# A change to a kernel

A Trainium2 kernel in Tile. Each change is traced through the code before it is run; then its result is given, and at the end why.

## The inputs

From the reference program:

~~~python
kernel_name = 'mk_flamingo_gated_d2_seqx_r8_10b4d6'
~~~

The reference program's inputs, by name, type and shape:

~~~text
x: float32 [4, 256, 256]
ctx_1024: float32 [4, 1601, 128]
mask_BxS2_bf1: bool [4, 1601]
g_xattn: float32 [2]
g_ffn: float32 [2]
L0_xattn_Wq: float32 [256, 256]
L0_xattn_bq: float32 [256]
L0_xattn_Wk: float32 [128, 256]
L0_xattn_bk: float32 [256]
L0_xattn_Wv: float32 [128, 256]
L0_xattn_bv: float32 [256]
L0_xattn_Wkv_dca: float32 [128, 512]
L0_xattn_bkv_dca: float32 [512]
L0_xattn_qn_w: float32 [16]
L0_xattn_qn_b: float32 [16]
L0_xattn_kn_w: float32 [16]
L0_xattn_kn_b: float32 [16]
L0_xattn_kn_dca_w: float32 [16]
L0_xattn_kn_dca_b: float32 [16]
L0_xattn_Wo: float32 [256, 256]
L0_xattn_bo: float32 [256]
L0_ffn_sw1: float32 [128, 256]
L0_ffn_swg: float32 [128, 256]
L0_ffn_sw2: float32 [256, 128]
L0_ffn_rw1: float32 [16, 128, 64]
L0_ffn_rwg: float32 [16, 128, 64]
L0_ffn_rw2: float32 [16, 64, 128]
L0_ffn_Wg: float32 [16, 256]
L0_ffn_Wdown: float32 [64, 256]
L0_ffn_Wup: float32 [256, 64]
L0_ffn_biases: float32 [16]
L1_xattn_Wq: float32 [256, 2048]
L1_xattn_Wk: float32 [128, 1024]
L1_xattn_Wv: float32 [128, 1024]
L1_xattn_Wo: float32 [2048, 256]
L1_ffn_W_up: float32 [1024, 256]
L1_ffn_W_gate: float32 [1024, 256]
L1_ffn_W_down: float32 [256, 1024]
~~~

## The kernel

This version passes the check below. Parts that the changes do not touch are left out, as marked.

~~~python
import math
from contextlib import ExitStack
import concourse.bass as bass
import concourse.tile as tile
from concourse import mybir
from concourse._compat import with_exitstack
from concourse.masks import make_identity
F32 = mybir.dt.float32
BF16 = mybir.dt.bfloat16
I32 = mybir.dt.int32
U8 = mybir.dt.uint8
AF = mybir.ActivationFunctionType
ALU = mybir.AluOpType
AX = mybir.AxisListType
PSUM = bass.MemoryType.PSUM
# ... lines 16 to 18 left out
P = 128
B, S, D = 4, 256, 256
NT = B * S // P
# ... lines 22 to 26 left out
NKT = (S2 + P - 1) // P
TAIL = S2 % P
TMAIN = TAIL - DCA
H = 16
# ... lines 31 to 46 left out
def tile_gated_cross_blocks(ctx: ExitStack, tc: tile.TileContext, a: dict, out: bass.AP):
    nc = tc.nc
    base = ctx.enter_context(tc.tile_pool(name="base", bufs=1))
# ... lines 50 to 52 left out
    for t in range(NT):
        xs.append(base.tile([P, D], F32, name=f"x{t}"))
    def load_x(t):
        nc.sync.dma_start(out=xs[t], in_=a["x"][t * P : (t + 1) * P, :])
    xnT = [base.tile([P, DC, S], F32, name=f"xnT{b}") for b in range(B)]
    ident = base.tile([P, P], F32, name="ident")
    make_identity(nc, ident)
    ident_bf = base.tile([P, P], BF16, name="ident_bf")
    nc.vector.tensor_copy(ident_bf, ident)
    ones = base.tile([P, P], F32, name="ones")
    nc.gpsimd.memset(ones, 1.0)
    nhalf = base.tile([P, 4 * H], F32, name="nhalf")
    nc.gpsimd.memset(nhalf, -0.5)
    gate = base.tile([P, 4], F32, name="gate")
    def load_gates():
        for i, n in enumerate(("g_xattn", "g_ffn")):
# ... lines 69 to 81 left out
    def layernorm_T(b, pst, tag="ps_t"):
        for _ in layernorm_steps(b, pst, tag):
            pass
    def layernorm_steps(b, pst, tag="ps_t"):
        mv = small.tile([P, QT, 2], F32, name="ln_mv")
        for i in range(QT):
            st = small.tile([P, 6], F32, name="ln_st")
            nc.vector.bn_stats(st, xs[b * QT + i])
            nc.vector.bn_aggr(mv[:, i, :], st)
        rstd = small.tile([P, QT], F32, name="ln_rstd")
        nc.vector.tensor_scalar_add(rstd, mv[:, :, 1], 1e-5)
        nc.gpsimd.tensor_tensor(rstd, rstd, nhalf[:, :QT], ALU.pow)
        yield
        xns = [lnp.tile([P, D], F32, name="xn") for i in range(QT)]
        for i, xn in enumerate(xns):
            nc.vector.tensor_scalar(
                xn, xs[b * QT + i], mv[:, i, 0:1], rstd[:, i : i + 1], ALU.subtract, ALU.mult
            )
        yield
        for i, xn in enumerate(xns):
            pt = pst.tile([P, 512], F32, name=tag)
            for c in range(DC):
                nc.tensor.transpose(pt[:, c * P : (c + 1) * P], xn[:, c * P : (c + 1) * P], ident)
            nc.scalar.copy(
                xnT[b][:, :, i * P : (i + 1) * P],
                pt[:, : DC * P].rearrange("p (c t) -> p c t", c=DC),
            )
            yield
# ... lines 110 to 117 left out
    def load_feed_forward(space):
        at = 0
        def carve(rows, *shape):
            nonlocal at
            n = math.prod(shape)
            t = space[:rows, at : at + n]
            at += n
            names = "xyz"[: len(shape)]
            return t if len(shape) == 1 else t.rearrange(
                f"p ({' '.join(names)}) -> p {' '.join(names)}", **dict(zip(names, shape))
# ... lines 128 to 134 left out
        for i, n in enumerate(("rw1T", "rwgT")):
# ... lines 136 to 149 left out
    def select_steps():
        nc.gpsimd.memset(fw["sel"], 0.0)
        yield
        for k in range(PARTS):
            nc.gpsimd.affine_select(
                out=fw["sel"], in_=fw["sel"], pattern=[[-1, E], [0, P]], compare_op=ALU.not_equal, fill=1.0, base=-k * E,
# ... lines 156 to 158 left out
    NS, HS, RW, W, NP = H // 4, 4, 64, 32, 3
    VW = HD0 + 1
    KPAD = NKT * P
# ... lines 162 to 164 left out
    with ExitStack() as ph:
# ... lines 166 to 168 left out
        hp = ph.enter_context(tc.tile_pool(name="l0h", bufs=2))
        qp = ph.enter_context(tc.tile_pool(name="l0q", bufs=2))
        ps_s = ph.enter_context(tc.tile_pool(name="l0ps_s", bufs=3, space=PSUM))
        ps_o = ph.enter_context(tc.tile_pool(name="l0ps_o", bufs=1, space=PSUM))
        ps_m = ph.enter_context(tc.tile_pool(name="l0ps_m", bufs=1, space=PSUM))
        groups = [[0, 1, 2], [3, 4, 5], [6, 7, 8], [9, 10, 11], [12]]
        GN = 3
        def load_group(b, gi):
            k0 = groups[gi][0] * P
            n = min(GN * P, NMAIN - k0)
            t = fix.tile([P, GN * P], F32, name="ctxg", bufs=4)
            nc.sync.dma_start(out=t[:, :n], in_=a["ctxT"][:, b, k0 : k0 + n])
            return t
        wkv = wp.tile([P, 2 * D], F32, name="wkv")
        bkv = wp.tile([P, 2 * D], F32, name="bkv")
        nc.sync.dma_start(out=wkv[:, :D], in_=a["L0_xattn_Wk"])
        nc.sync.dma_start(out=wkv[:, D:], in_=a["L0_xattn_Wv"])
        fetched = {(0, 0): load_group(0, 0)}
        for t in range(QT):
            load_x(t)
        nc.sync.dma_start(out=bkv[:, :D], in_=a["L0_xattn_bk"].partition_broadcast(P))
        nc.sync.dma_start(out=bkv[:, D:], in_=a["L0_xattn_bv"].partition_broadcast(P))
        fetched[0, 1] = load_group(0, 1)
        wq = load(wp, "wq0", [P, DC, D], a["L0_xattn_Wq"].rearrange("(c p) n -> p c n", p=P))
        bq = bcast_row(wp, "L0_xattn_bq", D)
        fetched.update({(0, gi): load_group(0, gi) for gi in range(2, 4)})
        hn = {n: bcast_row(wp, f"L0_xattn_{n}", HD0) for n in ("qn_w", "qn_b", "kn_w", "kn_b", "kn_dca_w", "kn_dca_b")}
        early = ph.enter_context(ExitStack())
        lp = early.enter_context(tc.tile_pool(name="l0last", bufs=1))
        NB = B * DCA
        cd = lp.tile([P, NB], F32, name="cd")
        nc.sync.dma_start(out=cd.rearrange("p (b k) -> p b k", b=B), in_=a["ctxT"][:, :, NMAIN:])
        wdca = load(lp, "wdca", [P, 2 * D], a["Wkv_dca"])
        bdca = bcast_row(lp, "bkv_dca", 2 * D)
        load_gates()
        wo = load(wp, "wo0", [P, DC, D], a["L0_xattn_Wo"].rearrange("(c p) n -> p c n", p=P))
        bo = bcast_row(wp, "L0_xattn_bo", D)
        for t in range(QT, NT):
            load_x(t)
        kTs = [t.bitcast(BF16).rearrange("p (c k) -> p c k", c=H // 2) for t in kTs_f]
        vps = [fix.tile([P, NKT, H * VW + W - VW], F32, name=f"vp{i}") for i in range(2)]
        kps = [fix.tile([P, GN, H, RW], BF16, name=f"kp{i}") for i in range(2)]
        kp_last = fix.tile([P, 1, H, RW], BF16, name="kp_last")
        qps = [fix.tile([P, NP, QT, HS, RW], BF16, name=f"qp{i}") for i in range(2)]
        nc.gpsimd.memset(kp_last, 0.0)
        for t, n in ((kps[0], P), (kps[1], P), (kp_last, TMAIN)):
            nc.gpsimd.memset(t[:n, :, :, NP * HD0 :], 0.0)
            nc.gpsimd.memset(t[:n, :, :, NP * HD0 : NP * HD0 + 1], 1.0)
        for t in qps:
            nc.gpsimd.memset(t[:, :, :, :, NP * HD0 :].rearrange("p n i h e -> p (n i h) e"), 0.0)
        def center(t3):
            g = t3.shape[1]
            sm = small.tile([P, 2 * H], F32, name="cen", bufs=2)
            nc.vector.reduce_sum(sm[:, :g], t3, axis=AX.X)
            nc.vector.tensor_scalar_mul(sm[:, :g], sm[:, :g], 1.0 / HD0)
            nc.vector.tensor_tensor(t3, t3, bc_last(sm[:, :g], HD0), ALU.subtract)
        for t in (wkv, bkv):
            center(t.rearrange("p (h e) -> p h e", e=2 * HD0)[:, :, :HD0])
        def zero_padding():
            for t in vps:
                nc.gpsimd.memset(t[:, : NKT - 1, H * VW :], 0.0)
                nc.gpsimd.memset(t[:, NKT - 1], 0.0)
                ones_col = t[:, :, : H * VW].rearrange("p t (h e) -> p t h e", e=VW)[:, :, :, HD0]
                nc.gpsimd.memset(ones_col[:, : NKT - 1], 1.0)
                nc.gpsimd.memset(ones_col[:TMAIN, NKT - 1], 1.0)
            nc.gpsimd.memset(kTs[0][:, :, NMAIN:], 0.0)
        def split(dsts, src, eng, first_eng=None):
            def first():
                nc.scalar.copy(dsts[0], src)
                (first_eng or eng).tensor_tensor(src, src, dsts[0], ALU.subtract)
            def second():
# ... lines 240 to 254 stand in the diff
            def square():
                nc.scalar.activation(sq[:n, :g], src, AF.Square)
# ... lines 257 to 263 stand in the diff
        bmask = wp.tile([P, HG], F32, name="bmask")
        kdb = [wp.tile([P, DC, HG, DCA], F32, name=f"kdb{b}") for b in range(B)]
        vdb = [wp.tile([P, DC, HG, HD0], F32, name=f"vdb{b}") for b in range(B)]
        def prepare_last():
            nc.gpsimd.memset(bmask, 1.0)
            nc.gpsimd.affine_select(
                out=bmask, in_=bmask, pattern=[[-HD0, HG]], compare_op=ALU.is_ge, fill=0.0, base=0, channel_multiplier=1
            )
            nc.gpsimd.affine_select(
                out=bmask, in_=bmask, pattern=[[HD0, HG]], compare_op=ALU.is_ge, fill=0.0, base=HD0 - 1, channel_multiplier=-1
            )
            rep = lp.tile([NB, B, HG, DCA], F32, name="rep", bufs=1)
            for b in range(B):
                nc.gpsimd.tensor_copy(
                    rep[:, b], ident[:NB, b * DCA : (b + 1) * DCA].unsqueeze(1).to_broadcast([NB, HG, DCA])
                )
            pm = ps_m.tile([P, 512], F32, name="ps_m")
            nc.tensor.matmul(pm[:NB], lhsT=cd, rhs=wdca, start=True, stop=True)
            kd = lp.tile([P, H, HD0], F32, name="kd", bufs=1)
            vd = lp.tile([P, H, HD0], F32, name="vd", bufs=1)
            ph3, bd3, bm3 = (x.rearrange("p (h e) -> p h e", e=2 * HD0) for x in (pm[:NB], bdca[:NB], bkv[:NB]))
            nc.vector.tensor_tensor(kd[:NB], ph3[:, :, :HD0], bd3[:, :, :HD0], ALU.add)
            nc.vector.tensor_tensor(vd[:NB], ph3[:, :, HD0:], bd3[:, :, HD0:], ALU.add)
            nc.gpsimd.tensor_tensor(vd[:NB], vd[:NB], bm3[:, :, HD0:], ALU.add)
            center_n = small.tile([P, H], F32, name="cen_d", bufs=1)
            nc.vector.reduce_sum(center_n[:NB], kd[:NB], axis=AX.X)
            nc.vector.tensor_scalar_mul(center_n[:NB], center_n[:NB], 1.0 / HD0)
            nc.vector.tensor_tensor(kd[:NB], kd[:NB], bc_last(center_n[:NB], HD0), ALU.subtract)
            sqd = lp.tile([P, H, HD0], F32, name="sqd", bufs=1)
            nc.scalar.activation(sqd[:NB], kd[:NB], AF.Square)
            nc.vector.reduce_sum(v0[:NB, (NKT + QT) * H :], sqd[:NB], axis=AX.X)
            yield
            nc.gpsimd.tensor_tensor(kd[:NB], kd[:NB], bc_last(v0[:NB, (NKT + QT) * H :], HD0), ALU.mult)
            nc.gpsimd.tensor_tensor(kd[:NB], kd[:NB], bc_mid(hn["kn_dca_w"][:NB], H), ALU.mult)
            nc.gpsimd.tensor_tensor(kd[:NB], kd[:NB], bc_mid(hn["kn_dca_b"][:NB], H), ALU.add)
            yield
            pt = ps_m.tile([P, 512], F32, name="ps_m")
            for c in range(DC):
                nc.tensor.transpose(
                    pt[:, c * NB : (c + 1) * NB],
                    kd[:NB, c * HG : (c + 1) * HG, :].rearrange("p h d -> p (h d)"),
                    ident[:NB, :NB],
                )
            kdT = lp.tile([P, DC, NB], F32, name="kdT", bufs=1)
            nc.scalar.copy(kdT.rearrange("p c t -> p (c t)"), pt[:, : DC * NB])
            for b in range(B):
                for c in range(DC):
                    nc.gpsimd.tensor_tensor(
                        kdb[b][:, c], bc_mid(kdT[:, c, b * DCA : (b + 1) * DCA], HG), bc_last(bmask, DCA), ALU.mult
                    )
            yield
            for b in range(0, B, 2):
                pv = ps_m.tile([P, 512], F32, name="ps_m")
                for k in range(2):
                    nc.tensor.matmul(
                        pv[:, k * D : (k + 1) * D],
                        lhsT=rep[:, b + k].rearrange("p h k -> p (h k)"),
                        rhs=vd[:NB].rearrange("p h d -> p (h d)"),
                        start=True,
                        stop=True,
                    )
                for k in range(2):
                    for c in range(DC):
                        nc.vector.tensor_tensor(
                            vdb[b + k][:, c],
                            pv[:, k * D + c * P : k * D + (c + 1) * P].rearrange("p (h d) -> p h d", d=HD0),
                            bc_last(bmask, HD0),
                            ALU.mult,
                        )
                yield
        def key_project(b, gi, ctxg, kns, i):
            t = groups[gi][i]
            n = P if t < NKT - 1 else TMAIN
            if i == 0:
                kns[gi] = hp.tile([P, GN * H, HD0], F32, name="kn")
            pm = ps_m.tile([P, 512], F32, name="ps_m")
            nc.tensor.matmul(pm[:n], lhsT=ctxg[:, i * P : i * P + n], rhs=wkv, start=True, stop=True)
            p3, b3 = (x.rearrange("p (h e) -> p h e", e=2 * HD0) for x in (pm[:n], bkv[:n]))
            nc.vector.tensor_tensor(kns[gi][:n, i * H : (i + 1) * H], p3[:, :, :HD0], b3[:, :, :HD0], ALU.add)
            nc.scalar.copy(
                vps[b % 2][:n, t, : H * VW].rearrange("p (h e) -> p h e", e=VW)[:, :, :HD0], p3[:, :, HD0:]
            )
        def first_pair(t0, kn):
            pm = ps_s.tile([P, 2, 512], F32, name="ps_s")
            m, n = (2, P) if t0 < NKT - 1 else (1, TMAIN)
            for k in range(m):
                gi, i = divmod(t0 + k, GN)
                nc.tensor.matmul(
                    pm[:n, k], lhsT=fetched[0, gi][:, i * P : i * P + n], rhs=wkv, start=True, stop=True
# ... lines 353 to 355 left out
            nc.vector.tensor_tensor(
# ... lines 357 to 359 left out
                ALU.add,
# ... lines 361 to 364 left out
        def parts_of(gi):
            return kp_last if gi == len(groups) - 1 else kps[gi % 2]
        def key_parts(gi, kns):
            g = groups[gi]
            n = P if g[0] < NKT - 1 else TMAIN
            src = kns[gi][:n, : len(g) * H]
            kf = parts_of(gi)[:n, : len(g)].rearrange("p i h e -> p (i h) e")
# ... lines 372 to 374 left out
        def key_turn(b, gi):
            for i, t in enumerate(groups[gi]):
                n = P if t < NKT - 1 else (TMAIN + 15) // 16 * 16
                nc.sync.dma_start_transpose(
                    out=kTs[b % 2][:, :, t * P : t * P + n],
                    in_=parts_of(gi)[:n, i].rearrange("p h e -> p (h e)"),
                )
# ... lines 382 to 385 left out
        def query_project(b, i):
            pm = ps_m.tile([P, 512], F32, name="ps_m")
            for c in range(DC):
                nc.tensor.matmul(
                    pm[:, :D], lhsT=xnT[b][:, c, i * P : (i + 1) * P], rhs=wq[:, c, :], start=c == 0, stop=c == DC - 1
                )
            nc.vector.tensor_tensor(qraw[:, i].rearrange("p h d -> p (h d)"), pm[:, :D], bq, ALU.add)
        def query_parts(b):
            q3 = qraw.rearrange("p i h d -> p (i h) d")
            kb = hp.tile([P, GN * H, HD0], F32, name="kb", bufs=1)[:, : QT * H]
            def affine():
                nc.vector.tensor_tensor(q3, q3, bc_mid(hn["qn_w"], QT * H), ALU.mult)
                nc.vector.tensor_tensor(q3, q3, bc_mid(hn["qn_b"], QT * H), ALU.add)
            def fold():
                nc.vector.tensor_tensor(kb, q3, bc_mid(hn["kn_b"], QT * H), ALU.mult)
                nc.vector.reduce_sum(qcs[b % 2].rearrange("p i h -> p (i h)"), kb, axis=AX.X)
                nc.vector.tensor_tensor(kb, q3, bc_mid(hn["kn_w"], QT * H), ALU.mult)
            return (
                scale_heads(q3, P, QT * H)
                + [affine, fold]
                + split([qns[b % 2][:, j].rearrange("p i h e -> p (i h) e") for j in range(NP)], kb, nc.vector)
            )
        def last_tokens(b):
            qn = qraw
            for i in range(QT):
                pt = ps_m.tile([P, 512], F32, name="ps_m")
# ... lines 412 to 418 left out
                pm = ps_m.tile([P, 512], F32, name="ps_m")
# ... lines 420 to 438 left out
                nc.vector.tensor_tensor(pd, pd, bc_last(sm, DCA), ALU.mult)
                yield
                pt = ps_m.tile([P, 512], F32, name="ps_m")
# ... lines 442 to 448 left out
                pm = ps_m.tile([P, 512], F32, name="ps_m")
# ... lines 450 to 459 left out
        def stage_queries(b, s):
            qt = qps[s % 2]
            nc.gpsimd.memset(qt[:, :, :, :, NP * HD0].rearrange("p n i h -> p (n i) h"), 0.0)
            for j in range(NP):
                for i in range(QT):
                    nc.gpsimd.tensor_copy(
                        qt[:, j, i, :, : NP * HD0].rearrange("p h (n d) -> p h n d", d=HD0),
                        qns[b % 2][:, j, i, s * HS : (s + 1) * HS].unsqueeze(2).to_broadcast([P, HS, NP, HD0]),
                    )
        turned = {}
        def turn_queries(key, s):
            t = turned[key] = qp.tile([P, NP, QT, 2, P], BF16, name="qTs", bufs=4)
            nc.sync.dma_start_transpose(
                out=t.rearrange("p n i r q -> p (n i r) q"), in_=qps[s % 2].rearrange("p n i h e -> p (n i h e)")
            )
        CHUNKS = [(0, GN * P), (GN * P, GN * P), (2 * GN * P, GN * P), (3 * GN * P, NMAIN - 3 * GN * P)]
        greatest_of = {}
        def greatest_tile(u, n, i, r):
# ... lines 478 to 481 left out
            c0, w = CHUNKS[n]
            ps = ps_s.tile([P, 2, 512], F32, name="ps_s")
            for j in range(NP):
                for k in range(2):
                    rows = slice(k * RW, (k + 1) * RW)
                    nc.tensor.matmul(
                        ps[:, k, :w],
                        lhsT=qT[rows, j, i, r, :],
                        rhs=kT[rows, 2 * s + r, c0 : c0 + w],
# ... lines 491 to 495 left out
        def shift(u):
# ... lines 497 to 501 left out
            nc.vector.tensor_tensor(mx, mx, qc, ALU.add)
# ... lines 503 to 507 left out
        PAIRS = [(j, min(2, NKT - j)) for j in range(0, NKT, 2)]
        TILES = [(j, nj, r) for j, nj in PAIRS for r in (0, 2)]
# ... lines 510 to 520 left out
                            ps[:, k, jj * S : (jj + 1) * S].rearrange("p (i q) -> p i q", i=QT),
                            lhsT=kT[rows, 2 * s + r // 2, (j + jj) * P : (j + jj + 1) * P],
                            rhs=qT[rows, n, :, r // 2, :],
                            start=n == 0,
                            stop=n == NP - 1,
                        )
            e = ep.tile([P, 2, 512], F32, name="e")
            nc.scalar.activation(e[:, :, : nj * S], ps[:, :, : nj * S], AF.Exp)
            made[u, j, r] = e
        summed = {}
        def weigh(u, j, nj):
            b, s = slabs[u]
            if j == 0:
                summed[u] = ps_o.tile([P, 512], F32, name="ps_o")
            for jj in range(nj):
                for r in (0, 2):
                    for k in range(2):
                        h = s * HS + r + k
                        nc.tensor.matmul(
                            summed[u][(r + k) * W : (r + k + 1) * W, :S],
                            lhsT=vps[b % 2][:, j + jj, h * VW : h * VW + W],
                            rhs=made[u, j, r][:, k, jj * S : (jj + 1) * S],
                            start=j + jj == 0,
                            stop=j + jj == NKT - 1,
                        )
            for r in (0, 2):
                del made[u, j, r]
        def finish(u):
            b, s = slabs[u]
            oT = qp.tile([P, S], F32, name="oT", bufs=1)
            def take():
                nc.scalar.copy(oT, summed.pop(u)[:, :S])
            def norm():
                pt = ps_m.tile([P, 512], F32, name="ps_m")
                for i in range(QT):
                    nc.tensor.transpose(pt[:, i * P : (i + 1) * P], oT[:, i * P : (i + 1) * P], ident)
                for i in range(QT):
                    o3 = pt[:, i * P : (i + 1) * P].rearrange("p (h e) -> p h e", e=W)
                    rs = small.tile([P, HS], F32, name="rs0")
                    nc.vector.reciprocal(rs, o3[:, :, HD0])
                    on = qp.tile([P, HS, HD0], F32, name="on")
                    nc.vector.tensor_tensor(on, o3[:, :, :HD0], bc_last(rs, HD0), ALU.mult)
                    dst = aos[b % 2][i][:, s * HS * HD0 : (s + 1) * HS * HD0].rearrange("p (h d) -> p h d", d=HD0)
                    nc.gpsimd.tensor_tensor(dst, dst, on, ALU.add)
            steps = {0: [take], 2: [norm]}
            if s == NS - 1:
                aoT = {}
                def turn(i):
                    pt = ps_m.tile([P, 512], F32, name="ps_m")
                    for c in range(DC):
                        nc.tensor.transpose(pt[:, c * P : (c + 1) * P], aos[b % 2][i][:, c * P : (c + 1) * P], ident)
                    aoT[i] = qp.tile([P, DC, P], F32, name="aoT0")
                    nc.scalar.copy(aoT[i].rearrange("p c t -> p (c t)"), pt[:, : DC * P])
                def out_project(i):
                    t = b * QT + i
                    pm = ps_m.tile([P, 512], F32, name="ps_m")
                    for c in range(DC):
                        nc.tensor.matmul(pm[:, :D], lhsT=aoT[i][:, c, :], rhs=wo[:, c, :], start=c == 0, stop=c == DC - 1)
                    y = qp.tile([P, D], F32, name="y0", bufs=1)
                    nc.vector.tensor_tensor(y, pm[:, :D], bo, ALU.add)
                    nc.vector.scalar_tensor_tensor(xs[t], y, gate[:, 0:1], xs[t], ALU.mult, ALU.add)
                for i in range(QT):
                    steps[4 + i] = [lambda i=i: turn(i)]
                    steps[6 + i] = [lambda i=i: out_project(i)]
            return steps
        slabs = [(b, s) for b in range(B) for s in range(NS)]
# ... lines 587 to 607 stand in the diff
        def iterate(plan, at, it, count, stride=1):
            place(plan, at, [lambda: next(it, None)] * count, stride)
        nk0, ns0 = NKT * H * HD0, (NKT - 2 * GN) * H * HD0
        kn0 = kTs_f[1][:, :nk0].rearrange("p (g e) -> p g e", e=HD0)
        sq0 = kTs_f[1][:, nk0 : nk0 + ns0].rearrange("p (g e) -> p g e", e=HD0)
        v0 = lp.tile([P, (NKT + QT + 1) * H], F32, name="v0")
        nc.gpsimd.memset(v0, 1.0)
# ... lines 615 to 621 stand in the diff
                nc.scalar.activation(sq0[:n, (lo - t0) * H : (hi - t0) * H], kn0[:n, lo * H : hi * H], AF.Square)
            yield
            for n, lo, hi in todo:
                nc.vector.reduce_sum(v0[:n, lo * H : hi * H], sq0[:n, (lo - t0) * H : (hi - t0) * H], axis=AX.X)
            yield
        def parts(gi, first_eng):
            g = groups[gi]
            n = P if g[0] < NKT - 1 else TMAIN
            cols = slice(g[0] * H, (g[-1] + 1) * H)
            src = kn0[:n, cols]
            nc.gpsimd.tensor_tensor(src, src, bc_last(v0[:n, cols], HD0), ALU.mult)
            kf = parts_of(gi)[:n, : len(g)].rearrange("p i h e -> p (i h) e")
            for step in split([kf[:, :, j * HD0 : (j + 1) * HD0] for j in range(NP)], src, nc.gpsimd, first_eng):
                step()
            key_turn(0, gi)
        kv3 = [x.rearrange("p (h e) -> p h e", e=2 * HD0)[:, :, :HD0] for x in (wkv, bkv)]
        q3 = qraw.rearrange("p i h d -> p (i h) d")
        qcol = NKT * H
        last = prepare_last()
        ln0 = layernorm_steps(0, ps_m, "ps_m")
        center(kv3[0])
        next(ln0)
        center(kv3[1])
        first_pair(0, kn0)
        next(ln0)
        first_pair(2, kn0)
        for _ in ln0:
            pass
        lot = squares(0, GN)
        next(lot)
        center(wq.rearrange("p c (h e) -> p (c h) e", e=HD0))
        center(bq.rearrange("p (h e) -> p h e", e=HD0))
        next(lot)
        deviations(0, GN * H)
        query_project(0, 0)
        first_pair(4, kn0)
        query_project(0, 1)
        lot = squares(GN, 2 * GN)
        next(lot)
        sqq = hp.tile([P, GN * H, HD0], F32, name="sq", bufs=1)[:, : QT * H]
        nc.scalar.activation(sqq, q3, AF.Square)
        parts(0, nc.gpsimd)
        next(lot)
        deviations(GN * H, 2 * GN * H)
        nc.vector.reduce_sum(v0[:, qcol : qcol + QT * H], sqq, axis=AX.X)
        deviations(qcol, qcol + QT * H)
        for n in ("qn_w", "qn_b"):
            nc.gpsimd.tensor_scalar(hn[n], hn[n], HD0**-0.5, None, ALU.mult)
        nc.vector.tensor_tensor(q3, q3, bc_last(v0[:, qcol : qcol + QT * H], HD0), ALU.mult)
        affine, fold, first_split, second_split = query_parts(0)[3:]
        fetched[0, 4] = load_group(0, 4)
        first_pair(6, kn0)
        affine()
        first_pair(8, kn0)
        parts(1, nc.gpsimd)
        zero_padding()
        fold()
        first_pair(10, kn0)
        first_pair(12, kn0)
        next(last)
        lot = squares(2 * GN, NKT)
        next(lot)
        first_split()
        second_split()
        stage_queries(0, 0)
        turn_queries((0, 0), 0)
        next(lot)
        deviations(2 * GN * H, NKT * H)
        deviations(qcol + QT * H, qcol + (QT + 1) * H)
        stage_queries(0, 1)
        turn_queries((1, 0), 1)
        parts(2, nc.vector)
        for g in GREATEST[:8]:
            greatest_tile(0, *g)
        parts(3, nc.gpsimd)
        for g in GREATEST[8:12]:
            greatest_tile(0, *g)
        parts(4, nc.gpsimd)
        next(last)
        for g in GREATEST[12:]:
            greatest_tile(0, *g)
        next(last)
        shift(0)
        turn_queries((0, 1), 0)
        for g in GREATEST[:8]:
            greatest_tile(1, *g)
        stage_queries(0, 2)
        turn_queries((2, 0), 2)
        nc.gpsimd.memset(kTs[1][:, :, NMAIN:], 0.0)
        next(last)
        for _ in last:
            pass
        nc.scalar.activation(gate, gate, AF.Tanh)
        early.close()
        ep = ph.enter_context(tc.tile_pool(name="l0e", bufs=4))
        SLOTS = len(TILES)
        COUNT = [1, 1, 1, 1, 1, 1, 2] * 2
        todo = [(u, g) for u in range(1, len(slabs)) for g in GREATEST][8:]
# ... lines 720 to 757 stand in the diff
                    for slot, steps in finish(u - 1).items():
                        for step in steps:
                            place(plan, base_slot + slot, [step])
                for _ in range(COUNT[k]):
                    if todo:
                        v, g = todo.pop(0)
                        greatest_tile(v, *g)
                        if g == GREATEST[-1]:
                            shift(v)
                            turn_queries((v, 1), slabs[v][1])
                attend_tile(u, k)
                if k % 2 == 1 and k > 1:
                    weigh(u, *PAIRS[k // 2 - 1])
                run(plan, base_slot + k)
            turned.pop((u, 1))
            turned.pop((u, 0), None)
        end = len(slabs) * SLOTS
        weigh(len(slabs) - 1, *PAIRS[-1])
        for steps in finish(len(slabs) - 1).values():
            for step in steps:
                step()
        for _ in layernorm_steps(B - 1, ps_m, "ps_m"):
            pass
        keep_order(began)
    TQ, SETS = 32, 4
    KS = (S2 + SETS - 1) // SETS
    NB1 = (KS + TQ - 1) // TQ
    KP = NB1 * TQ
    CW = (SETS - 1) * KS + KP
    l1_stack = ExitStack()
    l1w = l1_stack.enter_context(tc.tile_pool(name="l1w", bufs=1, side="right"))
    ctxT = [l1w.tile([P, CW], F32, name=f"ctxT{b}") for b in range(B)]
    aq = l1w.tile([P, DC, H, P], F32, name="aq")
    vo = l1w.tile([P, H, D], F32, name="vo")
    masks, gates = {}, {}
    def prepare_mask(b):
        m8 = l1w.tile([P, S2], U8, name="m8")
        nc.sync.dma_start(out=m8, in_=a["mask"][b].partition_broadcast(P))
        ms = l1w.tile([P, KS], U8, name="ms")
        nc.gpsimd.memset(ms, 0.0)
        for i in range(SETS):
            n = min(KS, S2 - i * KS)
            nc.sync.dma_start(
                out=ms[i * TQ : (i + 1) * TQ, :n], in_=a["mask"][b, i * KS : i * KS + n].partition_broadcast(TQ)
            )
        yield
        masks[b] = l1w.tile([P, KS], F32, name="mk", bufs=2)
        nc.gpsimd.tensor_scalar(masks[b], ms, 1.0, -MASKED, ALU.subtract, ALU.mult)
        some = small.tile([P, 1], F32, name="some", bufs=2)
        nc.vector.tensor_reduce(some, m8, AX.X, ALU.max)
        gates[b] = small.tile([P, 1], F32, name="gate_b", bufs=2)
        nc.vector.tensor_tensor(gates[b], some, gate[:, 1:2], ALU.mult)
        yield
    with ExitStack() as ph:
        space = kTs_f[(B - 1) % 2]
        wk1 = fw["wk1"]
        wv1 = space[:, : NKV * HD1]
        wq1 = space[:, NKV * HD1 : NKV * HD1 + DC * H * HD1].rearrange("p (c n) -> p c n", c=DC)
        fp = ph.enter_context(tc.tile_pool(name="l1f", bufs=1))
        ft = ph.enter_context(tc.tile_pool(name="l1ft", bufs=2))
        wo1 = fp.tile([P, H, D], F32, name="wo1")
        nc.sync.dma_start(out=wv1, in_=a["L1_xattn_Wv"])
        for h in range(0, H, 4):
            cols = slice(h * HD1, (h + 4) * HD1)
            nc.sync.dma_start(out=wq1[:, :, cols], in_=a["L1_xattn_Wq"].rearrange("(c p) n -> p c n", p=P)[:, :, cols])
            nc.sync.dma_start(out=wo1[:, h : h + 4], in_=a["L1_xattn_Wo"].rearrange("(h p) n -> p h n", p=P)[:, h : h + 4])
        for b in range(B):
            nc.sync.dma_start(out=ctxT[b][:, :S2], in_=a["ctxT"][:, b, :])
            nc.gpsimd.memset(ctxT[b][:, S2:], 0.0)
        def fold_steps():
            for kv in range(NKV):
                cols = slice(kv * HD1, (kv + 1) * HD1)
                for r in range(GRP):
# ... lines 831 to 834 left out
                    if r == 0:
                        for i, w in enumerate((wk1, wv1)):
# ... lines 837 to 861 left out
        ps_h = ph.enter_context(tc.tile_pool(name="f0ps_h", bufs=2, space=PSUM))
        ps_acc = ph.enter_context(tc.tile_pool(name="f0ps_acc", bufs=2, space=PSUM))
        def squared_relu_times(dst, pg, pv, pw=None):
# ... lines 865 to 867 left out
            nc.vector.tensor_tensor(t1, pv, g, ALU.mult)
            if pw is not None:
                g2 = ep.tile([P, 512], F32, name="wgt_g")
                nc.vector.tensor_tensor(g2, pw, g, ALU.mult)
                g = g2
            nc.gpsimd.tensor_tensor(dst, t1, g, ALU.mult)
        HALF = 512
        for half in range(B * S // HALF):
            bs = range(half * HALF // S, (half + 1) * HALF // S)
            def from_x(ps, w, m):
                for k, b in enumerate(bs):
# ... lines 879 to 884 left out
            for i in range(HALF // P):
# ... lines 886 to 894 left out
                nc.vector.tensor_tensor(rank, prob, rbias, ALU.add)
# ... lines 896 to 900 left out
                nc.vector.scalar_tensor_tensor(wsel, rank, TAKEN, prob, ALU.is_equal, ALU.mult)
                nc.vector.reduce_sum(wsum, wsel, axis=AX.X)
                nc.vector.reciprocal(wsum, wsum)
                nc.vector.tensor_scalar(wsel, wsel, wsum, 2.5, ALU.mult, ALU.mult)
# ... lines 905 to 928 left out
            def add_pair(e, hTs):
                for i, hT in enumerate(hTs):
# ... lines 931 to 955 left out
            for i in range(HALF // P):
# ... lines 957 to 960 left out
                nc.vector.scalar_tensor_tensor(xs[t], py[:, :D], gate[:, 2:3], xs[t], ALU.mult, ALU.add)
# ... lines 962 to 968 left out
    with ExitStack() as ph:
        TT = S // TQ
        ps_sc = ph.enter_context(tc.tile_pool(name="l1ps_sc", bufs=4, space=PSUM))
        ps_m = ph.enter_context(tc.tile_pool(name="l1ps_m", bufs=1, space=PSUM))
        ps_o = ph.enter_context(tc.tile_pool(name="l1ps_o", bufs=1, space=PSUM))
        ps_y = ph.enter_context(tc.tile_pool(name="l1ps_y", bufs=1, space=PSUM))
        ps_n = ph.enter_context(tc.tile_pool(name="l1ps_n", bufs=1, space=PSUM))
# ... lines 976 to 985 left out
        def quantise():
            flat = [w.rearrange("p c n -> p (c n)") for w in fws]
            asum = small.tile([P, 3], F32, name="asum")
            for i, w in enumerate(flat):
                nc.vector.tensor_reduce(asum[:, i : i + 1], w, AX.X, ALU.add, apply_absolute_value=True)
                yield
            pm = ps_m.tile([P, 512], F32, name="ps_m")
            nc.tensor.matmul(pm[:, :3], lhsT=ones, rhs=asum, start=True, stop=True)
            scale = small.tile([P, 3], F32, name="qscale")
            nc.vector.tensor_scalar(scale, pm[:, :3], 1.0 / (D * FF), 1e-8, ALU.mult, ALU.add)
# ... lines 996 to 1000 left out
            for i, w in enumerate(flat):
                for c0, n in chunks(DC * FF, 256):
                    s = slice(c0, c0 + n)
                    up = ap.tile([P, 256], F32, name="q_up")
                    dn = ap.tile([P, 256], F32, name="q_dn")
                    nc.vector.tensor_scalar(up, w[:, s], hi[:, i : i + 1], scale[:, i : i + 1], ALU.is_gt, ALU.mult)
                    nc.vector.tensor_scalar(dn, w[:, s], lo[:, i : i + 1], scale[:, i : i + 1], ALU.is_lt, ALU.mult)
                    nc.gpsimd.tensor_tensor(up, up, dn, ALU.subtract)
                    nc.gpsimd.tensor_tensor(up, up, w[:, s], ALU.subtract)
                    nc.gpsimd.tensor_tensor(w[:, s], w[:, s], up, ALU.add)
# ... lines 1011 to 1017 left out
        def prepare_ctx(b):
            cx = contexts[b] = kvp.tile([P, NB1, P], F32, name="cx1")
            for g0 in range(0, NB1, 4):
# ... lines 1021 to 1028 left out
                pt = ps_m.tile([P, 512], F32, name="ps_m")
# ... lines 1030 to 1035 left out
        def project(u):
            b, h = units[u]
            queries[u] = sp.tile([P, S], F32, name="qT1")
            pm = ps_m.tile([P, 512], F32, name="ps_m")
# ... lines 1040 to 1042 left out
        def scores(u, t):
# ... lines 1044 to 1055 left out
            nc.vector.tensor_tensor_reduce(
                out=prs[u % 3][:, t, :KS], in0=ps[:, :KS], in1=masks[b], scale=-1.0, scalar=3.0e38,
                op0=ALU.add, op1=ALU.min, accum_out=least[u][:, t : t + 1],
# ... lines 1059 to 1066 left out
        def weigh_sets(u):
# ... lines 1068 to 1079 left out
            nc.vector.tensor_tensor(part, w, pn[:TT, P : 2 * P].rearrange(by_set, q=TQ), ALU.mult)
            nc.vector.reduce_sum(low, part.rearrange("p a q -> p q a"), axis=AX.X)
            nc.vector.reciprocal(low, low)
            nc.vector.tensor_tensor(w, w, bc_mid(low, SETS), ALU.mult)
# ... lines 1084 to 1088 left out
            for half in range(2):
                ts = slice(half * HALF, (half + 1) * HALF)
                p = prs[u % 3][:, ts, :KS]
                nc.gpsimd.tensor_tensor(p, p, bc_last(factors[:, ts], KS), ALU.mult)
# ... lines 1093 to 1123 left out
        def add_out(b):
            for i in range(QT):
                t = b * QT + i
                nc.vector.scalar_tensor_tensor(xs[t], ys[b][:, i], gates[b], xs[t], ALU.mult, ALU.add)
        units = [(b, h) for b in range(B) for h in range(H)]
        plan = {}
        def place(beat, *steps):
            plan.setdefault(beat, []).extend(steps)
# ... lines 1132 to 1136 left out
        for u, (b, h) in enumerate(units):
            k = 2 * u
            sets = weigh_sets(u)
            place((k + 2, MADE), once(sets), once(sets))
            place((k + 2, AFTER), once(sets))
            place((k + 3, MADE), once(sets), once(sets))
            for half in range(2):
                place((k + 4 + half, TURNED), lambda u=u, half=half: turn(u, half))
            cut = (NB1 + 1) // 2
            for half, blocks in enumerate((range(cut), range(cut, NB1))):
                place((k + 6 + half, THEN), *(lambda u=u, n=n: attend(u, n) for n in blocks))
            place((k + 7, AFTER), lambda u=u: take(u))
            place((k + 8, AFTER), lambda u=u: project_out(u))
            if u + 2 < len(units):
                place((k + 1, AFTER), lambda u=u: project(u + 2))
            if h == H - 1:
                place((k + 9, THEN), lambda b=b: add_out(b))
                norm = layernorm_steps(b, ps_m, "ps_m")
                for i in (0, 1, 2, 3):
                    place((k + 10 + i, AFTER), once(norm))
            if h == H - 3 and b + 1 < B:
                ready = prepare_mask(b + 1)
                place((k, AFTER), once(ready))
                place((k + 2, AFTER), once(ready))
        for b in range(B):
            cx = prepare_ctx(b)
            first = max(0, 2 * H * b - 4)
            for i in range(8):
                place((first + i // 2 if b == 0 else first + i, AFTER), once(cx))
        background = quantise()
        for i in range(3 + 1 + 24):
            place((6 + 3 * i, AFTER), once(background))
        beat = 0
        while plan or beat < 2 * len(units):
# ... lines 1171 to 1175 left out
            for where in range(4):
                for step in plan.pop((beat, where), []):
                    step()
# ... lines 1179 to 1181 left out
    with ExitStack() as ph:
        hp = ph.enter_context(tc.tile_pool(name="f1h", bufs=2))
        op = ph.enter_context(tc.tile_pool(name="f1o", bufs=2))
        ps_u = ph.enter_context(tc.tile_pool(name="f1ps_u", bufs=2, space=PSUM))
        ps_g = ph.enter_context(tc.tile_pool(name="f1ps_g", bufs=2, space=PSUM))
        ps_y = ph.enter_context(tc.tile_pool(name="f1ps_y", bufs=2, space=PSUM))
        wu, wgt, wd = fws
        for half in range(2):
            bs = range(half * 2, half * 2 + 2)
            hT = hp.tile([P, NFC, 512], F32, name="hT1")
            for f in range(NFC):
                pu = ps_u.tile([P, 512], F32, name="ps_u")
                pg = ps_g.tile([P, 512], F32, name="ps_g")
                for ps, w in ((pu, wu), (pg, wgt)):
                    for k, b in enumerate(bs):
# ... lines 1197 to 1206 left out
                nc.vector.tensor_tensor(hT[:, f, :], pg, act, ALU.mult)
            for i in range(4):
# ... lines 1209 to 1213 left out
                nc.vector.scalar_tensor_tensor(yo, py, gate[:, 3:4], xs[t], ALU.mult, ALU.add)
# ... lines 1215 to 1222 left out
def kernel(**inputs):
# ... lines 1224 to 1230 left out
    laid["x"] = given["x"].reshape(B * S, D)
# ... lines 1232 to 1247 left out
    out = nc.dram_tensor("out_0_dram", (B * S, D), _mybir.dt.float32, kind="ExternalOutput").ap()
# ... lines 1249 to 1251 left out
    return r.results[0]["out_0_dram"].reshape(B, S, D)
~~~

## The check

Each version is built for the chip and then run in the instruction-level simulator with its race detector on. The run must end, and the outputs must be finite and agree with the reference within bounds. A version can fail by a data race, a semaphore race, a deadlock, NaN or inf, wrong values, a read of memory that it has not written, or a refusal by the build. The simulator fills memory that was never written with NaN and refuses most reads of bytes that still belong to an earlier tile. Tile gives a tile its slot at its first write; tiles of one tag take their slots in the order in which the code first writes them, while other ready work may be reordered; a deadlock over slots is found when the kernel is built.

## Change 1, to the kernel above

~~~diff
--- before.py
+++ after.py
@@ -240,15 +240,21 @@
                 nc.scalar.copy(dsts[1], src)
                 eng.tensor_tensor(dsts[2], src, dsts[1], ALU.subtract)
             return [first, second]
-        def newton_rsqrt(v, n, g):
-            y = lp.tile([P, NKT * H], F32, name="nr_y")[:n, :g]
-            t = lp.tile([P, NKT * H], F32, name="nr_t")[:n, :g]
+        def newton_rsqrt(v, y, t):
             nc.vector.tensor_scalar(y.bitcast(I32), v.bitcast(I32), 1, None, ALU.arith_shift_right)
             nc.vector.tensor_scalar(y.bitcast(I32), y.bitcast(I32), -1.0, 1597463007.0, ALU.mult, ALU.add)
             for k in range(3):
                 nc.vector.tensor_tensor(t, y, y, ALU.mult)
                 nc.vector.scalar_tensor_tensor(t, t, -0.5, v, ALU.mult, ALU.mult)
                 nc.vector.scalar_tensor_tensor(v if k == 2 else y, t, 1.5, y, ALU.add, ALU.mult)
+        def pool_rsqrt(v, y, t):
+            nc.vector.tensor_scalar(y.bitcast(I32), v.bitcast(I32), 1, None, ALU.arith_shift_right)
+            nc.vector.tensor_scalar(y.bitcast(I32), y.bitcast(I32), -1.0, 1597463007.0, ALU.mult, ALU.add)
+            for k in range(3):
+                nc.gpsimd.tensor_tensor(t, y, y, ALU.mult)
+                nc.gpsimd.tensor_tensor(t, t, v, ALU.mult)
+                nc.gpsimd.tensor_scalar(t, t, -0.5, 1.5, ALU.mult, ALU.add)
+                nc.gpsimd.tensor_tensor(v if k == 2 else y, t, y, ALU.mult)
         def scale_heads(src, n, g):
             sq = hp.tile([P, GN * H, HD0], F32, name="sq", bufs=1)
             v = small.tile([P, GN * H], F32, name="hn_var", bufs=2)[:n, :g]
@@ -257,7 +263,8 @@
             def rsqrt():
                 nc.vector.reduce_sum(v, sq[:n, :g], axis=AX.X)
                 nc.vector.tensor_scalar(v, v, 1.0 / HD0, 1e-6, ALU.mult, ALU.add)
-                nc.gpsimd.tensor_tensor(v, v, nhalf[:n, :g], ALU.pow)
+                space = sq.rearrange("p g e -> p (g e)")[:n]
+                pool_rsqrt(v, space[:, :g], space[:, g : 2 * g])
             def scale():
                 nc.gpsimd.tensor_tensor(src, src, bc_last(v, HD0), ALU.mult)
             return [square, rsqrt, scale]
@@ -587,21 +594,33 @@
         def place(plan, at, steps, stride=1):
             for k, step in enumerate(steps):
                 plan.setdefault(at + k * stride, []).append(step)
-        def plan_keys(plan, b, p, l, offsets):
+        def plan_keys(plan, b, base, at, l):
             ctxg, kns = {}, {}
             for gi, g in enumerate(groups):
                 def fetch(gi=gi):
                     ctxg[gi] = fetched.pop((b, gi), None) or load_group(b, gi)
-                place(plan, max(p[0], p[gi] - 8), [fetch])
-                for i in range(len(g)):
-                    place(plan, p[gi] + i, [lambda gi=gi, i=i: key_project(b, gi, ctxg[gi], kns, i)])
-                def begin(gi=gi, at=l[gi]):
+                place(plan, base + max(at[0][0], at[gi][0] - 8), [fetch])
+                for i, slot in enumerate(at[gi]):
+                    place(plan, base + slot, [lambda gi=gi, i=i: key_project(b, gi, ctxg[gi], kns, i)])
+                def begin(gi=gi, slot=base + l[gi]):
                     steps = key_parts(gi, kns)
                     steps[0]()
-                    for o, step in zip(offsets[1:], steps[1:]):
-                        place(plan, at + o, [step])
-                    place(plan, at + offsets[-1] + 1, [lambda: key_turn(b, gi)])
-                place(plan, l[gi], [begin])
+                    for o, step in zip((1, 3, 4, 6), steps[1:]):
+                        place(plan, slot + o, [step])
+                    place(plan, slot + 7, [lambda: key_turn(b, gi)])
+                place(plan, base + l[gi], [begin])
+        def plan_queries(plan, b, base, ln_at, project_at, at):
+            ln = layernorm_steps(b, ps_m, "ps_m")
+            for slot in ln_at:
+                iterate(plan, base + slot, ln, 1)
+            for i, slot in enumerate(project_at):
+                place(plan, base + slot, [lambda i=i: query_project(b, i)])
+            def begin():
+                steps = query_parts(b)
+                steps[0]()
+                for slot, step in zip(at[1:], steps[1:]):
+                    place(plan, base + slot, [step])
+            place(plan, base + at[0], [begin])
         def run(plan, slot):
             for step in plan.pop(slot, []):
                 step()
@@ -615,7 +634,8 @@
         def deviations(c0, c1):
             v = v0[:, c0:c1]
             nc.vector.tensor_scalar(v, v, 1.0 / HD0, 1e-6, ALU.mult, ALU.add)
-            newton_rsqrt(v, P, c1 - c0)
+            y, t = (lp.tile([P, NKT * H], F32, name=f"nr_{k}")[:, : c1 - c0] for k in "yt")
+            newton_rsqrt(v, y, t)
         def squares(t0, t1):
             todo = [(n, lo, hi) for n, lo, hi in ((P, t0, min(t1, NKT - 1)), (TMAIN, NKT - 1, t1)) if lo < hi]
             for n, lo, hi in todo:
@@ -720,38 +740,35 @@
         plan = {}
         iterate(plan, 1, last_tokens(0), 12)
         fetched.update({(1, gi): load_group(1, gi) for gi in range(2)})
+        KEYS = (
+            [[0, 3, 4], [15, 17, 18], [20, 21, 22], [26, 27, 28], [31]],
+            [[0, 1, 3], [8, 9, 10], [13, 14, 15], [19, 20, 21], [26]],
+        )
+        PARTS_AT = ([6, 19, 23, 29, 32], [4, 11, 17, 23, 28])
         for u, (b, s) in enumerate(slabs):
             base_slot = u * SLOTS
             if s == NS - 1 and b + 2 < B:
                 fetched.update({(b + 2, gi): load_group(b + 2, gi) for gi in range(2)})
             if s == 0 and b + 1 < B:
-                n = b + 1
-                plan_keys(
-                    plan, n, *([x + base_slot for x in v] for v in ([0, 7, 14, 21, 28], [3, 10, 17, 24, 31])), [0, 1, 5, 6, 8]
-                )
-                ln = layernorm_steps(n, ps_m, "ps_m")
-                for slot in (0, 2, 4, 5):
-                    iterate(plan, base_slot + slot, ln, 1)
-                place(plan, base_slot + 6, [lambda n=n: query_project(n, 0)])
-                place(plan, base_slot + 8, [lambda n=n: query_project(n, 1)])
-                def begin_queries(n=n, at=base_slot + 10):
-                    steps = query_parts(n)
-                    steps[0]()
-                    for o, step in zip((1, 4, 5, 7, 9, 11), steps[1:]):
-                        place(plan, at + o, [step])
-                place(plan, base_slot + 10, [begin_queries])
-                iterate(plan, base_slot + 44, last_tokens(n), 12)
+                plan_keys(plan, b + 1, base_slot, KEYS[b > 0], PARTS_AT[b > 0])
+                iterate(plan, base_slot + 32, last_tokens(b + 1), 12)
+                if b == 0:
+                    plan_queries(plan, 1, base_slot, [0, 3, 9, 10], [13, 14], [15, 16, 18, 19, 20, 21, 23])
+                if b + 2 < B:
+                    plan_queries(
+                        plan, b + 2, base_slot + NS * SLOTS, [-8, -6, -4, -3], [-2, -1], [0, 1, 3, 4, 6, 8, 10]
+                    )
             if s == 0 and b > 0:
                 ln = layernorm_steps(b - 1, ps_m, "ps_m")
-                for slot in (27, 29, 31, 33):
+                for slot in (25, 27, 29, 31):
                     iterate(plan, base_slot + slot, ln, 1)
             if (b, s) == (B - 1, 0):
                 load_feed_forward(kTs_f[b % 2 - 1])
                 iterate(plan, base_slot + 20, select_steps(), 4, 8)
             if u + 3 < len(slabs):
                 b2, s2 = slabs[u + 3]
-                place(plan, base_slot + 10, [lambda b2=b2, s2=s2: stage_queries(b2, s2)])
-                place(plan, base_slot + 13, [lambda u=u, s2=s2: turn_queries((u + 3, 0), s2)])
+                place(plan, base_slot + 11, [lambda b2=b2, s2=s2: stage_queries(b2, s2)])
+                place(plan, base_slot + 14, [lambda u=u, s2=s2: turn_queries((u + 3, 0), s2)])
             for k in range(SLOTS):
                 if k == 0 and u > 0:
                     weigh(u - 1, *PAIRS[-1])
~~~

### Trace

1. Hunks, in order.
 - `newton_rsqrt(v, y, t)` now takes its scratch from the caller. `pool_rsqrt` is new: two DVE integer ops, then three rounds of four Pool ops.
 - `scale_heads`: the Pool `pow` is replaced by `pool_rsqrt`, with scratch cut from the "sq" tile (hp, bufs=1).
 - `plan_keys` takes explicit slots per group. `plan_queries` is new.
 - `deviations` allocates nr_y and nr_t from lp.
 - Main loop: new tables `KEYS` and `PARTS_AT`. Last tokens move from 44 to 32; query work for batch b+2 goes one batch early; layernorm of b-1 moves to 25..31; staging moves to 11 and the turn to 14.

2. Constants: H=16, HD0=16, GN*H=48, NKT=13 (groups reach 12), 7 pairs, so SLOTS=14, and NS=4. A batch spans 56 slots.

3. Are the `pool_rsqrt` operands legal? `space` is sq flattened to [n, 768]; y is columns 0..g-1 and t is g..2g-1. With g at most 48, that ends at 96. All operands are SBUF, so Pool may touch them. The shift and magic-number ops are those `deviations` already issues on DVE. `nc.gpsimd.tensor_scalar(t, t, -0.5, 1.5, ALU.mult, ALU.add)` has the same form as the Pool scalar ops elsewhere in the code.

4. Is the arithmetic right? t = y*y, t = t*v, t = 1.5 - 0.5t, result t*y: the Newton step for v^-0.5. Round k=2 writes v, after t has consumed v. The fp32 magic subtraction loses low bits of the seed only, as the Trainium skill says of the VectorE's fp32 ALU above 2^24; three rounds recover that.

5. Does scratch overwrite squares still needed? `nc.vector.reduce_sum(v, sq[:n, :g], axis=AX.X)` reads them first, and y is written afterwards through a view of the same tile, so dependency tracking sees the overlap. DVE to Pool handoffs on y are tracked too. No later step reads the squares.

6. Could "sq" with bufs=1 deadlock? A tile lives from begin to the next step. Batch 1 keys hold it at 6-7, 19-20, 23-24, 29-30, 32-33; queries at 15-16. For b>0: queries 0-1; keys 4-5, 11-12, 17-18, 23-24, 28-29. No two intervals interleave. hn_var lives from +1 to +3; at most two overlap, and bufs is 2.

7. Is "kn" (bufs=2) released in time? Use ends at l+6. First table: starts 0,15,20,26,31; ends 12,25,29,35,38. Group 2 (20) follows end 12; group 3 (26) follows 25, the tightest; group 4 (31) follows 29. Second table: starts 0,8,13,19,26; ends 10,17,23,29,34. Group 2 at 13 follows 10, group 3 at 19 follows 17, group 4 at 26 follows 23. No cycle. Parts also always begin after the last projection: 4<6, 18<19, 22<23, 28<29, 31<32; 3<4, 10<11, 15<17, 21<23, 26<28.

8. Fetches: `max(at[0][0], at[gi][0] - 8)` gives 0,7,12,18,23 for batch 1. Each fetch precedes its first projection (slot 0 lists fetch first). The fifth load at 23 takes the slot of group 0, done at 4. In the second table it is 18 against 3.

9. Do consumers see turned keys? Turns are at l+7: 13,26,30,36,39. Greatest tiles for slab 4 begin in the second half of slab 2, slot 35, eight by 41, the rest at 42..48. The GREATEST definition is left out, but the prologue's use of `[:8]`, `[8:12]`, `[12:]` around parts 2..4 indicates chunk order. Chunks 0 and 1 need turns 13 and 26; later ones need 30, 36, 39, all met. The second table turns by 35.

10. Are old keys or values overwritten? Batch b+1 shares buffers with b-1. The last weigh of b-1 runs at k==0 before `run(plan, ...)`, so key_project at slot 0 comes after it. The first turn is at 11, after the last attend.

11. qraw is one buffer: does a new projection clobber `last_tokens`? last_tokens(0) runs 1..12, query_project(1) at 13. Batch 1 parts end at 23 and its last_tokens run 32..43; query_project(2) is at 56-2=54. Batch 2 parts are 56..66, last_tokens(2) 88..99, projection of batch 3 at 110, last_tokens(3) at 144. The order is kept.

12. qns and qcs: parts of batch 1 finish at 23; staging of slab 4 is slot 14+11=25. For batch 2, parts finish at 66; staging of slab 8 is at slab 5 slot 11, i.e. 81. The old users of the buffer (batch 0 staging at 11, its last shift in slab 2) are past. The function returns seven query steps and the slot lists hold seven.

13. qps and qTs: shift(u+1) runs around slot 6, staging of u+3 into the same parity at 11, turn at 14, which is slot 0 of the next slab. Greatest tiles for u+3 start at slot 7 there. The qTs ring of four: the sixth tile (3,0) replaces (1,0), whose last read was slab 0 slot 6; (2,1) replaces (0,1), read last at slab 0's end. Free in time.

14. ps_m has bufs=1: a tile held over a yield of `last_tokens` could deadlock if another ps_m tile is first written before its last read. Part of its body is left out. The new run 32..43 meets no other ps_m user. In 1..12 the new meeting points are after steps 3 and 10; if the twelve steps are two rounds of six, these match steps 9 and 4, where the earlier plan already had ps_m users. This is likely harmless, not proved by a printed line.

15. aos: last_tokens(b+1) from 32 writes the buffer of b-1, whose out_project ends at slot 7; norm of the new batch starts at 58. Layernorms: batch 1 at 0,3,9,10 before projection 13; batch 2 at 48,50,52,53 before 54; b-1 at 25..31 after its xs update at 6,7. Their xn lives do not overlap.

16. Closures: `begin(gi=gi, slot=...)` binds per group, its inner lambda uses the parameter, and `plan_queries` binds b and base as arguments. `iterate` is defined before the first call. `deviations` runs only before `early.close()`, so lp is open for nr_y and nr_t. No pool grows.

17. Weighing: nothing certain is found. The riskiest new access is the Newton scratch inside the single "sq" slot, closed by begin and rsqrt standing one slot apart with no other begin between. The remaining doubt is the unseen part of `last_tokens`. The forecast is a pass.

Verdict before the run: it passes the check (chance of passing: 86 in 100).

### Result

The version passed the check. It also gave the right result on a Trainium2 chip.

## Why change 1 passed

A near version deadlocked:

~~~text
DeadlockException: Deadlock detected!
Tile kn_1657 (needed by I-1660, InstTensorTensor from kernel.py::349) is waiting for a slot of tag 'kn' (without tag= or offset=, a tile's tag is its name) of pool 'l0h' (bufs=2); all of that tag's slots are held by kn_1300, kn_1504.
Tile ps_m_1709 (needed by I-1710, InstMatmult from kernel.py::347) is waiting for a slot of tag 'ps_m' (without tag= or offset=, a tile's tag is its name) of pool 'l0ps_m' (bufs=1); all of that tag's slots are held by ps_m_1658.
If the tiles on a line above must be live at the same time, raise bufs= for their tag or give some of them another tag.
  line 1266, in kernel: with _tile.TileContext(nc) as tc:
~~~

From that version to this one:

~~~diff
--- before.py
+++ after.py
@@ -742,8 +742,8 @@
         fetched.update({(1, gi): load_group(1, gi) for gi in range(2)})
         KEYS = (
-            [[0, 3, 4], [15, 17, 18], [20, 21, 22], [24, 25, 26], [28]],
+            [[0, 3, 4], [15, 17, 18], [20, 21, 22], [26, 27, 28], [31]],
             [[0, 1, 3], [8, 9, 10], [13, 14, 15], [19, 20, 21], [26]],
         )
-        PARTS_AT = ([6, 19, 23, 27, 30], [4, 11, 17, 23, 28])
+        PARTS_AT = ([6, 19, 23, 29, 32], [4, 11, 17, 23, 28])
         for u, (b, s) in enumerate(slabs):
             base_slot = u * SLOTS
~~~

The place that the near version broke is the `kn` ring, which has two slots (`hp`, bufs=2). A group takes its slot at its first `key_project`. Its last read is the final split step, `nc.scalar.copy(dsts[1], src)` and the subtraction after it, placed six slots after `begin` by `zip((1, 3, 4, 6), steps[1:])`.

For batch 1, `PARTS_AT` `[6, 19, 23, 29, 32]` puts these last reads at 12, 25, 29, 35 and 38. Group 3 starts at 26, after group 1's 25; group 4 starts at 31, after group 2's 29. The margins are one and two slots. The second table leaves two or three.

The near version starts group 3 at 24, while groups 1 and 2 still read until 25 and 29. The code thus writes a third `kn` before the first is finished with. Likely `kn_1300` and `kn_1504` are groups 1 and 2, and `kn_1657` is group 3. The add that would drain `ps_m_1658` cannot run, so the single `ps_m` slot stays held and `ps_m_1709` waits too. Group 4 at 28 against 29 would repeat the overlap (not run). Why the scheduler could not run the slot-25 reads first is not shown.

The rule comes from the code's slot tables and the message.

The trace in hindsight. Step 7 decided it: its ends 12, 25, 29, 35, 38 recount correctly, and it named "group 3 (26) follows 25, the tightest", exactly where the near version broke.

Step 15 is false in "norm of the new batch starts at 58". `finish(u - 1)` is placed at the base of the following slab, so slab 4's `norm` stands at 70+2=72; the `norm` at slot 58 is slab 3's, still batch 0. The ordering it supported holds.

Step 1 overstates in "query work for batch b+2 goes one batch early": the work is planned one batch ahead, but it runs only 8 to 11 slots earlier than in the old tables.

Step 17 named the "sq" slot as the riskiest access, though step 7 had the narrower margin.

Step 9 rested on the unprinted `GREATEST` order, and step 14 on an assumed two rounds of six in `last_tokens`. The pass settles that neither deadlocks nor gives wrong values here.

To carry over. When a software-pipelined slot table is retimed, compare for each tag the slot of the first write of tile n+bufs with the slot of the last read of tile n, here `begin` plus 6; a start even one slot early can deadlock the build.
